# A change to a kernel

A Trainium2 kernel in raw Bass. Each change is traced through the code before it is run; then its result is given, and at the end why.

## The inputs

From the reference program:

~~~python
kernel_name = 'mk_vit_tower_cls_d2_tok_img1024_r4_d69e80'
~~~

The reference program's inputs, by name, type and shape:

~~~text
x: float32 [8, 512, 256, 4]
cls_tok: float32 [1, 1, 256]
L0_tok_weight: float32 [256, 4]
L0_tok_weighted_sum: float32 [256, 256]
L0_attn_sf_w: float32 [256, 256]
L0_attn_sf_b: float32 [256]
L0_attn_mask: float32 [256, 256]
L0_attn_wq: float32 [256, 256]
L0_attn_bq: float32 [256]
L0_attn_wk: float32 [256, 256]
L0_attn_bk: float32 [256]
L0_attn_wv: float32 [256, 256]
L0_attn_bv: float32 [256]
L0_attn_wo: float32 [256, 256]
L0_attn_bo: float32 [256]
L0_attn_ff1_w: float32 [1024, 256]
L0_attn_ff1_b: float32 [1024]
L0_attn_ff2_w: float32 [256, 1024]
L0_attn_ff2_b: float32 [256]
L0_attn_g1: float32 [256]
L0_attn_b1: float32 [256]
L0_attn_g2: float32 [256]
L0_attn_b2: float32 [256]
L0_attn_g3: float32 [256]
L0_attn_b3: float32 [256]
L0_ffn_w_gate: float32 [704, 256]
L0_ffn_w_up: float32 [704, 256]
L0_ffn_w_down: float32 [256, 704]
L1_attn_w_in: float32 [1024, 256]
L1_attn_b_in: float32 [1024]
L1_attn_w_conv: float32 [512, 1, 4]
L1_attn_b_conv: float32 [512]
L1_attn_w_xproj: float32 [32, 512]
L1_attn_w_dt: float32 [16, 512]
L1_attn_b_dt: float32 [16]
L1_attn_w_out: float32 [256, 512]
L1_ffn_W_qkv: float32 [256, 768]
L1_ffn_b_qkv: float32 [768]
L1_ffn_W_gate: float32 [256, 8]
L1_ffn_b_gate: float32 [8]
L1_ffn_W_experts: float32 [8, 256, 256]
L1_ffn_b_experts: float32 [8, 256]
~~~

## The kernel

This version passes the check below. Parts that the changes do not touch are left out, as marked.

~~~python
import concourse.bass as bass
from concourse import mybir
from contextlib import ExitStack
import numpy as np
FP32 = mybir.dt.float32
BF16 = mybir.dt.bfloat16
U32 = mybir.dt.uint32
ALU = mybir.AluOpType
ACT = mybir.ActivationFunctionType
AX = mybir.AxisListType.X
P = 128
B, S, D, DP1 = 8, 512, 256, 4
KD = D // P
NH, HD = 16, 16
# ... lines 15 to 18 left out
E = 8
TB = S // P
# ... lines 21 to 43 left out
def past(eng, sem, value):
    if not isinstance(value, int) or value > 0:
        eng.wait_ge(sem, value)
class Chain:
    def __init__(self, eng, sem, base=0):
        self.eng, self.sem, self.base, self.n = eng, sem, base, 0
# ... lines 50 to 61 left out
    def sb(self, name, shape, dt=FP32):
        return self.ctx.enter_context(self.nc.sbuf_tensor(f"{self.name}_{name}", shape, dt))
    def sem(self, name):
        self.used.append(self.nc.alloc_semaphore(f"{self.name}_{name}"))
        return self.used[-1]
# ... lines 67 to 74 left out
def col(env, name, k=0):
# ... lines 76 to 79 left out
        self.region, self.sem, self.at, self.loads = region, sem, 0, []
# ... lines 81 to 110 left out
def pass_constants(nc, env, io):
    a = Area(nc, "const")
    with a.ctx:
# ... lines 114 to 117 left out
        def _(sp):
# ... lines 119 to 121 left out
            sp.dma_start(env.h[0:B, 0, :], io["cls_tok"][0].to_broadcast([B, D])).then_inc(s_in, 16)
# ... lines 123 to 136 left out
def pass_tokens(nc, env, io):
    a = Area(nc, "tok")
    KT = DP1 * KD
    ps = env.ps
    with a.ctx:
# ... lines 142 to 163 left out
        def _(sp):
            load_weight(sp, wsT[:, :, :], io["wsT"], s_w)
            sp.dma_start(wd[:, :, :], io["wdT"].rearrange("d o -> (d o)").rearrange("(a n) -> a n", a=1)
                         .to_broadcast([P, DP1 * D]).rearrange("p (d o) -> p d o", d=DP1)).then_inc(s_w, 16)
# ... lines 168 to 171 left out
            for s, u, n in looped_tiles(sp):
                if known(s) == 0:
                    continue
                for half, used in enumerate((s_tok0, s_tok)):
                    if known(s) >= 3:
                        sp.wait_ge(used, s - 2)
                    ks = slice(half * KT // 2, (half + 1) * KT // 2)
                    sp.dma_start(xin[:, u, ks, :], io["xk"][s - 1, :, ks, :]).then_inc(s_xin[2 * half + u], 16)
# ... lines 180 to 255 left out
        def _(dve):
# ... lines 257 to 271 left out
            for s, u, n in looped_tiles(dve, 5):
# ... lines 273 to 282 left out
                nc.vector.tensor_scalar(x0[:, u, :], env.h[:, s, :], mv[:, u, 0:1], rs[:, u, 0:1],
                                        ALU.subtract, ALU.mult).then_inc(s_x0, 1)
# ... lines 285 to 290 left out
class Norm:
    def __init__(self, nc, env, a):
        self.nc, self.env = nc, env
# ... lines 294 to 301 left out
        nc, env = self.nc, self.env
# ... lines 303 to 309 left out
        nc, env = self.nc, self.env
# ... lines 311 to 314 left out
    def apply(self, dve, src, s, u, s_T):
# ... lines 316 to 318 left out
        self.nc.vector.tensor_scalar(self.z[:, u, :], src, self.mv[:, u, 0:1], self.rs[:, u:u + 1],
                                     ALU.subtract, ALU.mult).then_inc(self.s_z, 1)
QK_W = 4 * P
SLOTS = 6
RUNS = ((0, 3), (3, 2), (5, 1))
HG = 4
NG = NH // HG
HALF = NH // 2
# ... lines 327 to 330 left out
def load_stacks(sp, io, m, b, qs, ks, sem, runs=RUNS):
    for at, n in runs:
        rows = slice(0, 2 * HD * n, 2) if at == 0 else slice(2 * HD * (at - 3) + 1, 2 * HD * (at - 3 + n), 2)
# ... lines 334 to 337 left out
def pass_qkv(nc, env, io):
    a = Area(nc, "qkv")
    ps = env.ps
    with a.ctx:
# ... lines 342 to 355 left out
        s_took = a.sem("took")
# ... lines 357 to 471 left out
        def _(act):
# ... lines 473 to 498 left out
            def take_class(b):
# ... lines 500 to 503 left out
                nc.scalar.activation(cls_p[:, b % 2, 0, :], ps[0:NH, 6 + b % 2, :], ACT.Relu).then_inc(s_cls, 1)
# ... lines 505 to 513 left out
        def _(pool):
# ... lines 515 to 518 left out
            def class_value():
# ... lines 520 to 522 left out
                pool.sem_inc(s_took, 1)
                ch.link(nc.gpsimd.tensor_copy(v0p[:, 0, :], row))
                pool.sem_inc(s_took, 1)
                ch.link(nc.gpsimd.tensor_tensor(v0r[:, :], row, v0p[:, 0, :], ALU.subtract))
                pool.sem_inc(s_took, 1)
                ch.link(nc.gpsimd.tensor_copy(v0p[:, 1, :], v0r[:, :]))
                pool.sem_inc(s_took, 1)
                nc.gpsimd.tensor_tensor(v0p[:, 2, :], v0r[:, :], v0p[:, 1, :], ALU.subtract).then_inc(s_v0p, 1)
                pool.wait_ge(s_v0p, 1)
                pool.sem_inc(s_took, 1)
# ... lines 533 to 542 left out
        def _(dve):
# ... lines 544 to 559 left out
            def split(s, u):
                dve.wait_ge(s_p0, s + 1)
                past(dve, s_p2, s - 1)
                nc.vector.tensor_tensor(by_block(rest[:, u, :]), by_block(qkf[:, u, :]), part_of(parts, u, 0), ALU.subtract).then_inc(s_rest, 1)
# ... lines 564 to 573 left out
            def class_part(b, i):
# ... lines 575 to 580 left out
                if i == 0:
                    nc.vector.tensor_tensor(rest_c, whole, part[:, 0, :], ALU.subtract).then_inc(c_cls, 1)
                elif i == 1:
                    nc.vector.tensor_copy(part[:, 1, :], rest_c).then_inc(c_cls, 1)
                else:
                    nc.vector.tensor_tensor(part[:, 2, :], rest_c, part[:, 1, :], ALU.subtract).then_inc(s_clsp, 1)
# ... lines 587 to 613 left out
        self.qs, self.ks = (area.sb(f"{m}{n}", [HD * SLOTS, HALF, S], BF16) for m in ("qs", "ks"))
# ... lines 615 to 619 left out
        at, f = self.n * HALF * (HD + 1), HALF * (HD + 1)
        sp.dma_start(self.v[:, :, :], io["v_all"][bass.ds(1 + TB * b, TB), :, at:at + f].rearrange("n p f -> p n f"))\
            .then_inc(self.s_values, 16)
class Causal:
    def __init__(self, nc):
        self.area = Area(nc, "first")
        self.s_stacks, self.s_values, self.s_cls = (self.area.sems(n, 2) for n in ("stacks", "values", "cls"))
        self.s_const = self.area.sem("const")
    def reserve(self):
        self.first = Half(self.area, 0, self.s_stacks[0], self.s_values[0])
# ... lines 630 to 635 left out
        for at, n in runs:
# ... lines 637 to 643 left out
        for at, n in RUNS:
# ... lines 645 to 648 left out
def pass_causal(nc, env, io):
    a = Area(nc, "causal")
    ps = env.ps
    R = HD * SLOTS
    with a.ctx:
# ... lines 654 to 665 left out
        s_sc, s_relu, s_p = (a.sems(n, HG) for n in ("sc", "relu", "p"))
        s_pv, s_ctxs, s_t, s_o, c_dve = (a.sem(n) for n in ("pv", "ctxs", "t", "o", "c_dve"))
        block = a.block()
        STEPS = NG * TB
        def bank_of(q, j):
            return BANKS[(HG * q + j) % len(BANKS)]
        def weighed(j, kt):
            at = kt * S - kt * (kt - 1) // 2 * P
            return w[:, j, at:at + S - kt * P]
        @block.sync
        def _(sp):
# ... lines 677 to 680 left out
            for b in range(1, B):
                if b >= 2:
                    sp.wait_ge(s_pv, STEPS * (b - 2) + TB * (NG - 1) + 1)
                ahead.load_class(sp, io, b)
                for half in range(2):
                    sp.wait_ge(s_sc[HG - 1], STEPS * (b - 1) + STEPS // 2 * (half + 1))
                    halves[half].load_stacks(sp, io, b)
                    sp.wait_ge(s_pv, STEPS * (b - 1) + STEPS // 2 * (half + 1))
                    halves[half].load_values(sp, io, b)
        @block.tensor
        def _(pe):
# ... lines 692 to 697 left out
            def scores(b, g, kt):
# ... lines 699 to 702 left out
                for j in range(HG):
                    last_q, last_j = divmod(HG * q + j - len(BANKS), HG)
                    past(pe, s_p[last_j] if last_j % 2 else s_relu[last_j], last_q + 1)
                    nc.tensor.matmul(ps[:, bank_of(q, j), kt * P:S], halves[half].ks[:, hh + j, kt * P:(kt + 1) * P],
                                     halves[half].qs[:, hh + j, kt * P:S], start=True, stop=True).then_inc(s_sc[j], 1)
# ... lines 708 to 716 left out
            def values(b, g, kt):
                q = STEPS * b + TB * g + kt
                half, hh = g // 2, HG * (g % 2)
                bank = 4 + g % 2
                for j in range(HG):
                    pe.wait_ge(s_p[j], q + 1)
                    last = nc.tensor.matmul(ps[2 * HD * j:2 * HD * j + HD + 1, bank, kt * P:S],
                                            halves[half].v[:, kt, (hh + j) * (HD + 1):(hh + j + 1) * (HD + 1)],
                                            weighed(j, kt), start=False, stop=(kt == TB - 1),
                                            skip_group_check=True, tile_position=(0, 2 * HD * j))
                last.then_inc(s_pv, 1)
# ... lines 728 to 753 left out
        def _(act):
            def weigh(b, g, kt):
                q = STEPS * b + TB * g + kt
                for j in (0, 2):
                    act.wait_ge(s_sc[j], q + 1)
                    past(act, s_pv, q - TB + 1)
                    nc.scalar.activation(weighed(j, kt), ps[:, bank_of(q, j), kt * P:S], ACT.Relu).then_inc(s_relu[j], 1)
            def take(b, g):
                n = NG * b + g
                act.wait_ge(s_pv, TB * (n + 1))
# ... lines 764 to 774 left out
        def _(pool):
            pool.wait_ge(s_const, CONSTS)
            for b in range(0, B):
                for g in range(NG):
                    for kt in range(TB):
                        for j in (0, 2):
                            pool.wait_ge(s_relu[j], STEPS * b + TB * g + kt + 1)
                            nc.gpsimd.tensor_tensor(weighed(j, kt)[:, 0:P], weighed(j, kt)[:, 0:P], causal[:, 0:P],
                                                    ALU.mult).then_inc(s_p[j], 1)
        @block.vector
        def _(dve):
# ... lines 786 to 788 left out
            dve.sem_inc(s_prod, 1)
# ... lines 790 to 795 left out
            def weigh(b, g, kt):
                q = STEPS * b + TB * g + kt
                for j in (1, 3):
                    dve.wait_ge(s_sc[j], q + 1)
                    past(dve, s_pv, q - TB + 1)
                    nc.vector.scalar_tensor_tensor(weighed(j, kt), ps[:, bank_of(q, j), kt * P:S], 0.0,
                                                   causal[:, 0:S - kt * P], ALU.max, ALU.mult).then_inc(s_p[j], 1)
            def divide(b, g):
# ... lines 804 to 811 left out
                nc.vector.tensor_tensor(o.rearrange("p t (j d) -> p t j d", d=HD), sums[:, :, :, 0:HD],
                                        den[:, 1, :, :].rearrange("p t (j a) -> p t j a", a=1)
                                        .to_broadcast([P, TB, HG, HD]), ALU.mult).then_inc(s_o, 1)
# ... lines 815 to 839 left out
def round_blocks(nc, rows, done):
    for q in rows:
        q.ch.did(nc.vector.tensor_reduce(q.top, q.x_blocks, AX, ALU.max, apply_absolute_value=True))
# ... lines 843 to 863 left out
    for q, sem in zip(rows, done):
        q.ch.wait()
        nc.vector.tensor_tensor(q.val, q.val, q.spacing, ALU.subtract).then_inc(sem, 1)
# ... lines 867 to 879 left out
        q.ch.did(nc.vector.tensor_reduce(q.top, q.x_blocks, AX, ALU.max, apply_absolute_value=True))
# ... lines 881 to 889 left out
    for q, sem in zip(rows, masked):
        q.ch.wait()
        nc.vector.tensor_scalar(q.spacing.bitcast(U32), q.val.bitcast(U32), 0x7F800000, None, ALU.bitwise_and).then_inc(sem, 1)
def snap_blocks(dve, nc, rows, gaps, done):
    for q, (sem, value) in zip(rows, gaps):
        dve.wait_ge(sem, value)
        q.ch.did(nc.vector.scalar_tensor_tensor(q.val, q.gap, MAGIC, q.val, ALU.add, ALU.add))
    for q, sem in zip(rows, done):
        q.ch.wait()
        nc.vector.scalar_tensor_tensor(q.val, q.val, MAGIC, q.gap, ALU.subtract, ALU.subtract).then_inc(sem, 1)
# ... lines 900 to 902 left out
    ps = env.ps
# ... lines 904 to 1063 left out
def pass_fp4(nc, env, io):
    a = Area(nc, "fp4")
    ps = env.ps
    GW = I4 // 2
    T_Z, G0, U0, T_H, DN = 0, 1, 3, 5, 7
    with a.ctx:
# ... lines 1070 to 1098 left out
        def _(sp):
# ... lines 1100 to 1105 left out
            for i in range(3):
                sp.dma_start(runs[:, i * n:(i + 1) * n, :], zero.to_broadcast([P, n, BLANK * D])).then_inc(env.s_blank_z, 16)
# ... lines 1108 to 1246 left out
        def _(dve):
# ... lines 1248 to 1270 left out
            for s, u, n in tiles():
# ... lines 1272 to 1277 left out
                qs, masked, gaps, done = zip(*rows)
# ... lines 1279 to 1295 left out
def pass_ssm_in(nc, env, io):
    a = Area(nc, "ssm")
    ps = env.ps
    X0, Z16, T0, PR = 0, 4, 5, 7
    H = DC - 1
    with a.ctx:
# ... lines 1302 to 1355 left out
        def _(pe):
            pre.wait(pe)
            def turn(b):
                w = width(b)
                for t in range(1 if w == B else TB):
                    s = 0 if w == B else 1 + TB * b + t
                    bank = T0 if w == B else T0 + (1 + t) % 2
# ... lines 1363 to 1403 left out
        def _(act):
            pre.wait(act)
            def take_zT(b):
                n = b + 1
                w = width(b)
                for t in range(1 if w == B else TB):
                    s = 0 if w == B else 1 + TB * b + t
                    bank = T0 if w == B else T0 + (1 + t) % 2
# ... lines 1412 to 1462 left out
        def _(dve):
# ... lines 1464 to 1500 left out
            dve.sem_inc(s_xb0, 1)
# ... lines 1502 to 1515 left out
def pass_experts(nc, env, io):
    a = Area(nc, "moe")
    ps = env.ps
# ... lines 1519 to 1525 left out
    with a.ctx:
# ... lines 1527 to 1537 left out
        w_b = flat_x[:, 6 * S * 2:6 * S * 2 + B * D].rearrange("p (b d) -> p b d", b=B)
# ... lines 1539 to 1564 left out
        after = room.rearrange("p a t -> p (a t)")[0:1, 0:2 * NSLOT * E].rearrange("p (n j e) -> p n j e", n=2, e=E)
# ... lines 1566 to 1585 left out
        s_u, s_e, s_l, s_m, s_a, s_ys, s_y0, s_h0, s_mm, s_h, c_dve = (
            a.sem(n) for n in ("u", "e", "l", "m", "a", "ysc", "y0s", "h0", "mm", "h", "c_dve"))
# ... lines 1588 to 1590 left out
        s_T, s_zT, s_g, s_mx, s_ex, s_qk, s_v, s_p0, s_rest, s_p1, s_p2, s_va = (
            a.sem(n) for n in ("T", "zTs", "gs", "mx", "exs", "qk", "vs", "p0", "rests", "p1", "p2", "va"))
# ... lines 1593 to 1611 left out
        def _(sp):
# ... lines 1613 to 1640 left out
            for j in range(NSLOT):
# ... lines 1642 to 1649 left out
                sp.dma_start(zs[j % NY], io["sorted"][bass.ds(row, P), :]).then_inc(s_zs[j % NY], 16)
            for j in range(NSLOT - LAST, NSLOT):
                row = sp.value_load(slot_row[0:1, j:j + 1], min_val=0, max_val=ROWS - P)
                sp.wait_ge(s_y, j + 1)
                sp.dma_start(io["sorted"][bass.ds(row, P), :], y[j % NY]).then_inc(s_last, 16)
# ... lines 1655 to 1660 left out
        def _(pe):
# ... lines 1662 to 1671 left out
            def carry(p):
# ... lines 1673 to 1679 left out
                last.then_inc(s_mm, 1)
# ... lines 1681 to 1806 left out
        def _(act):
# ... lines 1808 to 1812 left out
            nc.scalar.activation(t[:, EX, :], t[:, ABS, :], ACT.Exp, scale=-1.0).then_inc(s_e, 1)
# ... lines 1814 to 1816 left out
            nc.scalar.activation(t[:, AA, :], t[:, M, :], ACT.Exp, scale=-1.0).then_inc(s_a, 1)
# ... lines 1818 to 1861 left out
            act.wait_ge(s_mx, 1)
            nc.scalar.activation(ex[:, :, :], ex[:, :, :], ACT.Exp).then_inc(s_ex, 1)
            act.wait_ge(s_slots, 1)
            for j in range(NSLOT):
                e = act.value_load(slot_e[0:1, j:j + 1], min_val=0, max_val=E - 1)
                past(act, s_dM, j - NW + 1)
                nc.scalar.copy(w_now[:, j % NW, :, :].rearrange("p k d -> p (k d)"),
                               we[:, bass.ds(e, 1), :].rearrange("p a f -> p (a f)")).then_inc(s_dW, 1)
        @block.gpsimd
        def _(pool):
            nc.gpsimd.memset(no[:, :], 0.0)
            def deviation(p):
# ... lines 1874 to 1880 left out
                nc.gpsimd.tensor_tensor(nm[:, u, 0:w], no[:, :].to_broadcast([P, w]), nm[:, u, 0:w], ALU.subtract).then_inc(s_rs, 1)
# ... lines 1882 to 1904 left out
            for j in range(NSLOT - LAST):
                row = pool.value_load(slot_row[0:1, j:j + 1], min_val=0, max_val=ROWS - P)
                pool.wait_ge(s_y, j + 1)
                nc.gpsimd.dma_start(io["sorted"][bass.ds(row, P), :], y[j % NY]).then_inc(s_yout[j % NY], 16)
# ... lines 1909 to 1911 left out
        def _(dve):
# ... lines 1913 to 1949 left out
            def carried(p):
                dve.wait_ge(s_mm, p + 1)
# ... lines 1952 to 1998 left out
            def keep_class():
                dve.wait_ge(s_q0, 1)
                nc.vector.tensor_tensor(env.qk0[:, :, :], ps[:, QK[0], :].rearrange("p (n t) -> p n t", t=P)[:, :, 0:B],
                                        bias_4[:, :].rearrange("p (n a) -> p n a", a=1).to_broadcast([P, 4, B]), ALU.add)\
                    .then_inc(s_kq0, 1)
                dve.wait_ge(s_kq0, 1)
                for k in range(KD):
                    for w in range(2):
                        last = nc.vector.tensor_tensor(
                            kq[:, k, w, :, :], env.head_mask[:, k, :].rearrange("p (a h) -> p a h", a=1).to_broadcast([P, B, NH]),
                            env.qk0[:, 2 - 2 * w + k, :].rearrange("p (b a) -> p b a", a=1).to_broadcast([P, B, NH]), ALU.mult)
# ... lines 2010 to 2015 left out
            def slots():
# ... lines 2017 to 2019 left out
                ch.link(nc.vector.tensor_tensor(n, ps[0:1, CN, 0:E], base[0:1, :], ALU.subtract))
                ch.link(nc.vector.tensor_tensor(full[:, :, :], n.rearrange("p (e a) -> p e a", a=1).to_broadcast([1, E, NT]),
                                                steps[0:1, :].rearrange("p (a i) -> p a i", a=1).to_broadcast([1, E, NT]),
                                                ALU.is_gt))
                ch.link(nc.vector.tensor_reduce(t, full[:, :, :], AX, ALU.add))
                ch.link(nc.vector.tensor_tensor(order[:, :, :], t.rearrange("p (a e) -> p a e", a=1).to_broadcast([1, E, E]),
                                                upto[0:1, :].rearrange("p (i e) -> p i e", i=E), ALU.mult))
                ch.link(nc.vector.tensor_reduce(last, order[:, :, :], AX, ALU.add))
                ch.link(nc.vector.tensor_tensor(after[:, 0, :, :],
                                                number[0:1, :].rearrange("p (j a) -> p j a", a=1).to_broadcast([1, NSLOT, E]),
                                                last.rearrange("p (a e) -> p a e", a=1).to_broadcast([1, NSLOT, E]), ALU.is_ge))
                ch.did(nc.vector.tensor_reduce(slot_f[:, 0, :], after[:, 0, :, :], AX, ALU.add))
                ch.link(nc.vector.tensor_tensor(after[:, 1, :, :], after[:, 0, :, :],
                                                t.rearrange("p (a e) -> p a e", a=1).to_broadcast([1, NSLOT, E]), ALU.mult))
                ch.link(nc.vector.tensor_reduce(slot_f[:, 1, :], after[:, 1, :, :], AX, ALU.add))
                ch.did(nc.vector.tensor_scalar(slot_e[:, :], slot_f[:, 0, :], float(E - 1), None, ALU.min))
                ch.link(nc.vector.scalar_tensor_tensor(slot_f[:, 2, :], slot_f[:, 0, :], float(CAP // P), slot_f[:, 1, :],
                                                       ALU.mult, ALU.subtract))
# ... lines 2038 to 2040 left out
            def weigh():
                nc.vector.tensor_tensor(ex[:, :, :], top[:, :, :], top[:, :, 0:1].to_broadcast([P, NT, E]), ALU.subtract).then_inc(s_mx, 1)
                ch = Chain(dve, s_n, 1)
                dve.wait_ge(s_ex, 1)
                ch.link(nc.vector.tensor_reduce(total[:, :], ex[:, :, :], AX, ALU.add))
                ch.link(nc.vector.reciprocal(share[:, :], total[:, :]))
                nc.vector.tensor_tensor(gates[:, :, :], ex[:, :, 0:2],
                                        share[:, :].rearrange("p (s a) -> p s a", a=1).to_broadcast([P, NT, 2]), ALU.mult)
# ... lines 2049 to 2052 left out
            def result(j):
# ... lines 2054 to 2058 left out
                nc.vector.tensor_tensor(y[j % NY], ps[:, D_Y[j % 2], 0:D],
                                        b_rep[:, bass.ds(e, 1), :].rearrange("p a d -> p (a d)"), ALU.add).then_inc(s_y, 1)
# ... lines 2061 to 2089 left out
UNITS = 2 * B
MAXIMA = 4 * HALF
VW = HALF * (HD + 1)
LOADED = STACKS + 16
class Heads:
    def __init__(self, env, keep):
        rows = HD * SLOTS + 3
        self.qs = env.o.bitcast(BF16)[0:rows, 0:NT - 1, :].rearrange("p (a h) t -> p a h t", a=4)
        self.ks = env.x.bitcast(BF16)[0:rows, 0:NT - 1, :].rearrange("p (a h) t -> p a h t", a=4)
        early, at = env.early[1], 0
        self.v = early[:, at:at + 4 * TB * VW].rearrange("p (a t f) -> p a t f", a=4, t=TB)
        at += 4 * TB * VW
        self.room = early[:, at:at + 3 * S].rearrange("p (a t) -> p a t", t=S)
        at += 3 * S
        self.v0 = early[0:B, at:at + 2 * VW]
        at += 2 * VW
        self.own = early[0:HALF, at:at + VW].rearrange("h (g d) -> h g d", d=HD + 1)
        self.end = at + VW
        self.s_load, self.s_w = keep.sems("load", 4), keep.sem("heads_w")
    def load(self, sp, io, b, half, buf):
        load_stacks(sp, io, half, b, self.qs[:, buf, :, :], self.ks[:, buf, :, :], self.s_load[buf])
        sp.dma_start(self.v[:, buf, :, :], io["v_all"][bass.ds(1 + TB * b, TB), :, half * VW:(half + 1) * VW]
                     .rearrange("n p f -> p n f")).then_inc(self.s_load[buf], 16)
    def load_piece(self, sp, io, b, half, buf, i):
        if i < len(RUNS):
            load_stacks(sp, io, half, b, self.qs[:, buf, :, :], self.ks[:, buf, :, :], self.s_load[buf], RUNS[i:i + 1])
        else:
            sp.dma_start(self.v[:, buf, :, :], io["v_all"][1 + TB * b:1 + TB * (b + 1), :, half * VW:(half + 1) * VW]
                         .rearrange("n p f -> p n f")).then_inc(self.s_load[buf], 16)
# ... lines 2119 to 2121 left out
class Slot:
    def __init__(self, s, i=None):
        self.s, self.i = s, i
    def has(self, k):
        return self.i is not None or 0 <= self.s - k < UNITS
    def follows(self):
        return self.i is not None or self.s >= 3
    def n(self, k):
        return self.s - k if self.i is None else 4 * self.i + (self.s - k)
    def b(self, k):
        return (self.s - k) // 2 if self.i is None else 2 * self.i + (self.s - k) // 2
    def half(self, k):
        return (self.s - k) % 2
    def buf(self, k):
        return (self.s - k) % 4
# ... lines 2137 to 2141 left out
def pass_attend(nc, env, io):
    a = Area(nc, "attend")
    ps = env.ps
    R = HD * SLOTS
    CR, KR, NR = 72, 96, 104
    SPLIT = slice(KR, NR + HALF)
    GROUPS = ((0, 3), (32, 2), (64, 1))
    RING = 3
    SC, MX, CTX, MISC = 0, RING, 2 * RING, 2 * RING + 1
    with a.ctx:
# ... lines 2152 to 2158 stand in the diff
        v0r = a.sb("v0r", [B, 2 * VW])
        prod = a.sb("prod", [P, KD, B])
        own_s = a.sb("own_s", [HALF, 2, B])
        mx = a.sb("mx", [P, TB, HALF])
        mm = a.sb("mm", [P, TB, HALF])
        side = a.sb("side", [P, TB, P])
# ... lines 2165 to 2175 left out
        cls = a.sb("cls", [B, D])
        ctx, turned = room[:, 0:2, :], room[:, 2, :]
        den = a.sb("den", [P, TB, HG])
        o = a.sb("o", [P, 2, TB, HG * HD])
# ... lines 2180 to 2185 stand in the diff
        s_sc, s_p = (a.sems(n, HG) for n in ("sc", "p"))
        land = env.early[0][:, 0:8 * D].rearrange("p (n d) -> p n d", n=8)
        s_land, s_e, s_e1 = a.sems("land", 8), a.sem("e"), a.sem("e1")
        s_pv, s_ctxs, s_t, s_n, s_o, c_max, c_cls, c_div, s_cw, s_took, s_zero, s_cls, s_out, c_parts = (
            a.sem(n) for n in ("pv", "ctxs", "t", "n", "os", "c_max", "c_cls", "c_div", "cws", "took", "zero",
# ... lines 2191 to 2196 stand in the diff
                sp.wait_ge(s_o, NG * b + NG)
                sp.sem_inc(s_took, 1)
                sp.dma_start(io["out"][bass.ds(b, 1), 1:S + 1, :].rearrange("a (t p) d -> p (a t) d", p=P),
                             env.h[:, bass.ds(1 + TB * b, TB), :]).then_inc(s_out, 16)
            def class_rows():
# ... lines 2202 to 2213 left out
                for at, n in GROUPS:
# ... lines 2215 to 2225 left out
            for x in slots():
                if x.has(1):
                    u = x.half(1)
                    sp.wait_ge(s_np, x.n(1) + 1)
                    past(sp, s_pv, STEPS * (x.n(1) - 1))
                    sp.sem_inc(s_took, 1)
                    for c in range(3):
                        sp.dma_start(qs[R + c:R + c + 1, x.buf(1), :, :], nparts[NR:NR + HALF, c, :]).then_inc(s_nmd[u], 16)
                if x.has(2) and (x.i is not None or x.s + 2 < UNITS):
                    sp.wait_ge(s_pv, STEPS * (x.n(2) + 1))
                    sp.sem_inc(s_took, 1)
                    heads.load(sp, io, x.b(-2), x.half(2), x.buf(2))
                if x.has(1):
                    sp.wait_ge(s_oc, x.n(1) + 1)
                    sp.sem_inc(s_took, 1)
                    sp.dma_start(io["o_cls"][bass.ds(x.b(1), 1), u * HALF * HD:(u + 1) * HALF * HD],
# ... lines 2242 to 2251 left out
        def _(pe):
# ... lines 2253 to 2256 left out
                                            env.head_mask[:, m, half * HALF:(half + 1) * HALF], prod[:, m, :],
                                            start=(m == 0), stop=(m == KD - 1))
            last.then_inc(s_self, 1)
            def max_scores(x, h, t):
# ... lines 2261 to 2268 stand in the diff
                    if x.i is None and x.s == 2:
                        pe.wait_ge(s_one, 1)
                    pe.wait_ge(s_nmd[x.half(2)], 48 * (x.b(2) + 1))
                g, kt = k // TB, k % TB
# ... lines 2273 to 2280 stand in the diff
                g, kt = k // TB, k % TB
                if kt == 0:
                    if n == 0 and g == 0:
                        pe.wait_ge(s_vb, 112)
                    if g == 0:
                        pe.wait_ge(s_cwp, n + 1)
                    past(pe, s_ctxs, 2 * n + g)
                    nc.tensor.matmul(ps[:, CTX, :], vb[:, b, half, 2 * HD * HG * g:2 * HD * HG * (g + 1)],
                                     cwp[:, half, :], start=True, stop=False, skip_group_check=True)
            def values(n, half, buf, k):
                g, kt = k // TB, k % TB
                for j in range(HG):
# ... lines 2293 to 2299 stand in the diff
                pe.wait_ge(s_ctxs, group + 1)
                past(pe, before, count)
                for t in range(TB):
                    last = nc.tensor.transpose(ps[:, MISC, t * P:(t + 1) * P], ctx[:, parity, t * P:(t + 1) * P],
                                               env.ident[:, :])
                last.then_inc(s_t, 1)
            def side_work(x, k):
                c = x.n(1)
                if k == 1 and x.has(1):
                    pe.wait_ge(s_nm, c + 1)
                    past(pe, s_oc, c)
                    past(pe, s_n, 2 * x.n(2) - 1)
                    for t in range(TB):
                        last = nc.tensor.transpose(ps[:, MISC, t * P:(t + 1) * P], side[:, t, :], env.ident[:, :])
                    last.then_inc(s_A, 1)
                if k == 2 and x.follows():
                    turn(2 * x.n(2) - 1, 1, *((s_AT, c + 1) if x.has(1) else (s_oc, UNITS)))
                if k == 4 and x.has(1):
                    pe.wait_ge(s_P, c + 1)
                    past(pe, s_n, 2 * x.n(2))
                    pe.sem_inc(s_took, 1)
# ... lines 2321 to 2324 left out
                if k == 5 and x.has(1):
                    pe.wait_ge(s_PT, c + 1)
                    pe.sem_inc(s_took, 1)
                    for t in range(TB):
                        last = nc.tensor.matmul(ps[0:HALF, MISC, 0:VW], pT[:, t, :], v[:, x.buf(1), t, :],
                                                start=(t == 0), stop=(t == TB - 1))
                    last.then_inc(s_C, 1)
                if k == 6 and x.has(2):
                    turn(2 * x.n(2), 0, *((s_t2, c + 1) if x.has(1) else (s_n, 2 * x.n(2))))
                if k == 7 and x.has(1):
                    pe.wait_ge(s_t2, c + 1)
                    past(pe, s_n, 2 * x.n(2) + 1)
                    pe.sem_inc(s_took, 1)
                    nc.tensor.matmul(ps[0:1, MISC, 0:VW], env.ones[0:HALF, 0:1], t1[:, 1, :, :].rearrange("h g d -> h (g d)"),
                                     start=True, stop=True).then_inc(s_D, 1)
# ... lines 2340 to 2359 stand in the diff
        def _(act):
            def take(group, parity):
                act.wait_ge(s_pv, TB * (group + 1))
                past(act, s_t, group - 1)
                nc.scalar.copy(ctx[:, parity, :], ps[:, CTX, :]).then_inc(s_ctxs, 1)
            def class_work(x, k):
                c, u = x.n(1), x.half(1)
                if k == 1 and x.has(1):
# ... lines 2368 to 2370 left out
                if k == 2 and x.has(1):
                    act.wait_ge(s_AT, c + 1)
                    past(act, s_cwp, c)
                    nc.scalar.activation(cw[:, :], turned[0:CR, :], ACT.Exp)
                    nc.scalar.activation(cwp[:, u, :], turned[0:CR, :], ACT.Exp).then_inc(s_cw, 1)
                if k == 3 and x.has(1):
# ... lines 2377 to 2379 left out
                    nc.scalar.activation(m1[:, 3:4], own_s[:, u, bass.ds(x.b(1), 1)], ACT.Exp, bias=m1[:, 2:3])\
                        .then_inc(s_ps, 1)
                    nc.scalar.activation(pc[:, :], turned[KR:KR + HALF, :], ACT.Exp, bias=m1[:, 2:3]).then_inc(s_P, 1)
            for x in slots():
                c, u = x.n(1), x.half(1)
                for k in range(STEPS):
# ... lines 2386 to 2392 stand in the diff
                            if j == 3 and k == 4:
                                take(2 * x.n(2), 0)
# ... lines 2395 to 2401 stand in the diff
                    if k == 4 and x.has(1):
                        act.wait_ge(s_B, c + 1)
                        past(act, s_C, c)
                        nc.scalar.copy(pT[:, :, :], ps[:, MISC, 0:TB * HALF].rearrange("p (t h) -> p t h", h=HALF))\
# ... lines 2406 to 2408 left out
        def _(pool):
            def add(group, parity, b, g):
                pool.wait_ge(s_n, group + 1)
                pool.wait_ge(s_e, TB * (b + 1))
                pool.sem_inc(s_took, 1)
                rows = bass.ds(1 + TB * b, TB)
                hs = env.h[:, rows, HG * HD * g:HG * HD * (g + 1)]
                nc.gpsimd.tensor_tensor(hs, hs, o[:, parity, :, :], ALU.add).then_inc(s_o, 1)
            def parts(x):
# ... lines 2418 to 2423 left out
                pool.sem_inc(s_took, 1)
# ... lines 2425 to 2427 left out
                ch.link(nc.gpsimd.tensor_tensor(rest, minus, p[0], ALU.subtract))
                pool.sem_inc(s_took, 1)
                ch.link(nc.gpsimd.tensor_copy(p[1], rest))
                nc.gpsimd.tensor_tensor(p[2], rest, p[1], ALU.subtract).then_inc(s_np, 1)
                pool.wait_ge(s_np, c + 1)
                pool.sem_inc(s_took, 1)
            def class_weights(x):
# ... lines 2435 to 2437 left out
                pool.sem_inc(s_took, 1)
                ch.link(nc.gpsimd.tensor_tensor(cw[:, :], cw[:, :], cwp[:, u, :], ALU.subtract))
                pool.sem_inc(s_took, 1)
                ch.link(nc.gpsimd.tensor_copy(cwp[32:64, u, :], cw[32:64, :]))
                pool.sem_inc(s_took, 1)
                ch.link(nc.gpsimd.tensor_copy(cw1[64:CR, :], cw[64:CR, :]))
                pool.sem_inc(s_took, 1)
# ... lines 2445 to 2450 stand in the diff
                past(pool, s_e, i - 3)
                for j in range(2):
                    at = 2 * (i % 4) + j
                    nc.gpsimd.indirect_dma_start(land[:, at, :], None, io["sorted"],
                                                 bass.IndirectOffsetOnAxis(ap=env.pos[:, s, j:j + 1], axis=0))\
                        .then_inc(s_land[at], 16)
            def combine(i):
# ... lines 2458 to 2461 left out
                pool.sem_inc(s_took, 1)
                ch.link(nc.gpsimd.tensor_tensor(land[:, at:at + 2, :], land[:, at:at + 2, :],
                                                env.gates[:, s, :].rearrange("p (j a) -> p j a", a=1).to_broadcast([P, 2, D]),
                                                ALU.mult))
                pool.sem_inc(s_took, 1)
                ch.link(nc.gpsimd.tensor_tensor(env.h[:, s, :], env.h[:, s, :], land[:, at, :], ALU.add))
                pool.sem_inc(s_took, 1)
# ... lines 2469 to 2471 left out
            pool.sem_inc(s_took, 1)
            ch.link(nc.gpsimd.tensor_copy(v0p[:, 0, :], v0))
            pool.sem_inc(s_took, 1)
            ch.link(nc.gpsimd.tensor_tensor(v0r[:, :], v0, v0p[:, 0, :], ALU.subtract))
            pool.sem_inc(s_took, 1)
            ch.link(nc.gpsimd.tensor_copy(v0p[:, 1, :], v0r[:, :]))
            pool.sem_inc(s_took, 1)
            nc.gpsimd.tensor_tensor(v0p[:, 2, :], v0r[:, :], v0p[:, 1, :], ALU.subtract).then_inc(s_v0p, 1)
            pool.wait_ge(s_v0p, 1)
            pool.sem_inc(s_took, 1)
            nc.gpsimd.memset(vb[:, :, :, :], 0.0).then_inc(s_zero, 1)
# ... lines 2483 to 2488 stand in the diff
                for i in owed:
                    fetch(i)
                if x.follows():
                    add(2 * x.n(2) - 1, 1, x.b(3), 2 * x.half(3) + 1)
                for i in owed:
                    if x.follows():
                        pool.wait_ge(s_o, 2 * x.n(2))
                    elif x.s == 0:
                        pool.wait_ge(s_one, 1)
                    past(pool, s_e, i)
                    pool.sem_inc(s_took, 1)
                    combine(i)
                pool.wait_ge(s_e, min(2 * x.s + 2, NT))
                pool.sem_inc(s_took, 1)
                if x.has(2):
                    add(2 * x.n(2), 0, x.b(2), 2 * x.half(2))
            end = Slot(UNITS - 1)
            add(2 * UNITS - 1, 1, end.b(0), 2 * end.half(0) + 1)
        @block.vector
        def _(dve):
            nc.vector.memset(side[:, :, :], 0.0)
# ... lines 2510 to 2512 left out
            def largest(x):
                unit = x.n(0)
                dve.wait_ge(s_mx, MAXIMA * (unit + 1))
                past(dve, s_A, unit)
                rows = bass.ds(TB * x.b(0), TB)
                at = E + x.half(0) * HALF
                env.take_wait_dve()
# ... lines 2520 to 2532 stand in the diff
                ch = Chain(dve, c_cls, CL * c)
                dve.wait_ge(s_AT, c + 1)
                past(dve, s_P, c)
                ch.link(nc.vector.reduce_max(m1[:, 0:1], turned[KR:KR + HALF, :], AX))
                ch.link(nc.vector.tensor_tensor(m1[:, 1:2], m1[:, 0:1], own_s[:, x.half(1), bass.ds(x.b(1), 1)], ALU.max))
# ... lines 2538 to 2550 left out
            def class_divide(x):
# ... lines 2552 to 2557 left out
                nc.vector.tensor_tensor(oc[:, :, :], row[:, :, 0:HD],
                                        rc[:, :].rearrange("p (h a) -> p h a", a=1).to_broadcast([1, HALF, HD]),
                                        ALU.mult).then_inc(s_oc, 1)
            def divide(group, parity):
                dve.wait_ge(s_t, group + 1)
                past(dve, s_o, group - 1)
                sums = ps[:, MISC, :].rearrange("p (t j d) -> p t j d", j=HG, d=2 * HD)
                nc.vector.reciprocal(den[:, :, :], sums[:, :, :, HD:HD + 1].rearrange("p t j d -> p t (j d)")).then_inc(c_div, 1)
                dve.wait_ge(c_div, group + 1)
                nc.vector.tensor_tensor(o[:, parity, :, :].rearrange("p t (j d) -> p t j d", d=HD), sums[:, :, :, 0:HD],
                                        den[:, :, :].rearrange("p t (j a) -> p t j a", a=1)
                                        .to_broadcast([P, TB, HG, HD]), ALU.mult).then_inc(s_n, 1)
            for x in slots():
                for k in range(STEPS):
                    for t in range(TB):
                        if t == 1 and k == 2 and x.has(1):
                            class_max(x)
                        if t == 1 and k == 3 and x.follows():
                            divide(2 * x.n(2) - 1, 1)
                        if t == 3 and k == 5 and x.has(1):
                            class_own(x)
                        if t == 3 and k == 6 and x.has(2):
# ... lines 2580 to 2588 stand in the diff
            divide(2 * UNITS - 1, 1)
            dve.wait_ge(s_clsin, 16)
            dve.wait_ge(s_e, NT)
            env.take_wait_dve()
# ... lines 2593 to 2595 left out
def build(nc, io):
    keep = Area(nc, "keep")
    with keep.ctx:
        env = Lasting()
        env.h = keep.sb("h", [P, NT, D])
        env.x = keep.sb("x", [P, NT, D])
        env.o = keep.sb("o", [P, NT, D])
        env.ident = keep.sb("ident", [P, P])
        env.cols = keep.sb("cols", [P, NCOLS])
        env.ones = keep.sb("ones", [P, P])
        env.mhalf = keep.sb("mhalf", [P, 1])
        env.eps = keep.sb("eps", [P, 1])
        env.qk0 = keep.sb("qk0", [P, 4, B])
        env.kbd = keep.sb("kbd", [P, KD, NH])
        env.head_mask = keep.sb("head_mask", [P, KD, NH])
        env.gap = keep.sb("gap", [P, 1])
        env.ps = keep.ctx.enter_context(nc.psum_tensor("ps", [P, 8, 512], FP32))
        env.gap_pool = keep.sb("gap_pool", [P, 1])
# ... lines 2614 to 2617 left out
        env.take_wait_dve, env.take_wait_pool = take_wait_dve, take_wait_pool
        env.early = [keep.sb("early0", [P, 6400]), keep.sb("early1", [P, 5400])]
        env.ahead = {}
        for name, region in (("qkv", 0), ("mlp", 1), ("fp4", 0), ("ssm", 1), ("scan", 1), ("moe", 0)):
            env.ahead[name] = Ahead(env.early[region], keep.sem(f"w_{name}"))
# ... lines 2623 to 2638 left out
        at = w.at
        for e in range(E):
            w.matrix(io["W_experts"][e])
        w.we = env.early[0][:, at:w.at].rearrange("p (e f) -> p e f", e=E)
        w.b_g, w.b_v, w.route = w.row(io["b_gate"]), w.row(io["b_v1"]), w.row(io["route"])
        w.tri = w.rows(io["tri"])
        at = w.at
        env.pos = env.early[0][:, at:at + 2 * NT].bitcast(U32).rearrange("p (s j) -> p s j", j=2)
        env.gates = env.early[0][:, at + 2 * NT:at + 4 * NT].rearrange("p (s j) -> p s j", j=2)
        env.heads = Heads(env, keep)
        env.cs = env.early[1][:, env.heads.end:env.heads.end + (NT - 1) * GC].rearrange("p (n c) -> p n c", c=GC)
        env.s_blank, env.s_blank_z = keep.sem("blank"), keep.sem("blank_z")
        env.planes = env.x.rearrange("p n d -> p (n d)")[:, BLANK * D:BLANK * D + 5 * SEQ].rearrange("p (n t) -> p n t", n=5)
        for step in PASSES:
# ... lines 2653 to 2658 left out
            elif step is not pass_causal:
                step(nc, env, io)
PASSES = [pass_constants, pass_tokens, pass_qkv, pass_causal, pass_mlp, pass_fp4, pass_ssm_in, pass_experts, pass_attend]
def kernel(**inputs):
# ... lines 2663 to 2674 left out
    sent = {
# ... lines 2676 to 2679 left out
        "head_mask": by_element(_np.kron(_np.eye(NH, dtype=_np.float32), _np.ones((1, HD), _np.float32))).T,
        "row_pick": _np.kron(_np.eye(P, B, dtype=_np.float32), _np.ones((1, NH), _np.float32)),
        "own": _np.kron(_np.eye(NH, dtype=_np.float32), _np.ones((1, HD + 1), _np.float32)),
# ... lines 2683 to 2732 left out
def scratch(nc, io):
    io["qk_parts"] = nc.dram_tensor("qk_parts", (2, SLOTS, P, NT, P), BF16, kind="Internal").ap()
    io["v_all"] = nc.dram_tensor("v_all", (NT, P, NH * (HD + 1)), FP32, kind="Internal").ap()
# ... lines 2736 to 2741 left out
~~~

## The check

Each version is built for the chip and then run in the instruction-level simulator with its race detector on. The run must end, and the outputs must be finite and agree with the reference within bounds. A version can fail by a data race, a semaphore race, a deadlock, NaN or inf, wrong values, a read of memory that it has not written, or a refusal by the build. The simulator fills memory that was never written with NaN and refuses most reads of bytes that still belong to an earlier tile. The race detector takes semaphore waits and drains, with what follows from them, as order. Queue order serves between TensorE's matmuls and transposes, except in the row-tile case below; on another engine it does not order a compute instruction's write after an earlier compute instruction's read, whatever the distance. It also counts as data races, when nothing orders them, two engines on one PSUM bank and 32-partition quadrant, reads included; two matmuls from different row tiles of one tiling mode into one bank and quadrant; and two Pool instructions in which different Q7 cores both read or both write the same 16 partitions, the cores being counted from each operand's start partition. A wait on an engine's compute instruction covers its earlier compute instructions. Most reads of SBUF or PSUM bytes last written under another tensor's name are refused, padding included.

## Change 1, to the kernel above

~~~diff
--- before.py
+++ after.py
@@ -2152,7 +2152,8 @@
         heads = env.heads
         qs, ks, v, room, v0, own = heads.qs, heads.ks, heads.v, heads.room, heads.v0, heads.own
         s_load, s_w = heads.s_load, heads.s_w
-        w = a.sb("w", [P, HG, 2, S])
+        w_a = a.sb("w", [P, HG, 2, S])
+        w_b = env.early[0][:, 8 * D:8 * D + HG * 2 * S].rearrange("p (j u t) -> p j u t", j=HG, u=2)
         vbd = a.sb("vbd", [HALF, B, 2, HALF, HD + 1])
         vb = a.sb("vb", [CR, B, 2, HALF * 2 * HD], BF16)
         v0p = a.sb("v0p", [B, 3, 2 * VW], BF16)
@@ -2180,6 +2181,7 @@
         s_one, s_prod, s_self, s_vb, s_diag, s_clsin, s_v0p, c_v0, s_cwp, c_cw = (
             a.sem(n) for n in ("one", "prods", "self", "vbs", "diag", "clsin", "v0ps", "c_v0", "cwps", "c_cw"))
         s_nmd = a.sems("nmd", 2)
+        s_mm = a.sem("mm")
         s_msc, s_mx, s_nm, s_A, s_AT, s_np, s_D1, s_P, s_ps, s_B, s_PT, s_C, s_t2, s_D, s_oc, s_oo = (
             a.sem(n) for n in ("msc", "mxs", "nm", "A", "AT", "np", "D1", "P", "pss", "B", "PT", "C", "t2", "D",
                                "ocs", "oo"))
@@ -2191,6 +2193,8 @@
                                "cls", "out", "c_parts"))
         block = a.block()
         STEPS = 2 * TB
+        def weighed(j, k):
+            return (w_a, w_b)[k // 2 % 2][:, j, k % 2, :]
         @block.sync
         def _(sp):
             def store(b):
@@ -2261,8 +2265,15 @@
                 i = TB * h + t
                 if i == 0:
                     pe.wait_ge(s_load[x.buf(0)], LOADED * (x.turn(0) + 1))
-                past(pe, s_mx, MAXIMA * x.n(0) + (i - RING + 1 if i >= RING else (-1, 0, 0)[i]))
-                nc.tensor.matmul(ps[:, MX + i % RING, :], qs[0:R, x.buf(0), h, t * P:(t + 1) * P], ks[0:R, x.buf(0), h, :],
+                if x.s < 2:
+                    at = MAXIMA * x.s + i
+                    past(pe, s_mx, (at - 2 * RING) // 2 * 2 + 2)
+                    bank = at % (2 * RING)
+                else:
+                    first = (60, 60, 64) if x.s == 2 else [MAXIMA * x.n(0) + n for n in (-1, 0, -2)]
+                    past(pe, s_mx, MAXIMA * x.n(0) + i - RING + 1 if i >= RING else first[i])
+                    bank = MX + (i + 1) % RING
+                nc.tensor.matmul(ps[:, bank, :], qs[0:R, x.buf(0), h, t * P:(t + 1) * P], ks[0:R, x.buf(0), h, :],
                                  start=True, stop=True).then_inc(s_msc, 1)
             def scores(x, k, j):
                 if k == 0 and j == 0:
@@ -2273,8 +2284,10 @@
                 i = HG * k + j
                 if i >= RING:
                     pe.wait_ge(s_p[(i - RING) % HG], STEPS * x.n(2) + (i - RING) // HG + 1)
+                elif x.s == 2:
+                    pe.wait_ge(s_mx, (62, 62, 64)[i])
                 else:
-                    past(pe, s_p[(2, 3, 1)[i]], STEPS * x.n(2))
+                    pe.wait_ge(s_p[(2, 3, 1)[i]], STEPS * x.n(2))
                 nc.tensor.matmul(ps[:, SC + i % RING, :], ks[:, x.buf(2), HG * g + j, kt * P:(kt + 1) * P],
                                  qs[:, x.buf(2), HG * g + j, :], start=True, stop=True).then_inc(s_sc[j], 1)
             def class_values(n, b, half, k):
@@ -2293,7 +2306,7 @@
                     pe.wait_ge(s_p[j], STEPS * n + k + 1)
                     last = nc.tensor.matmul(ps[2 * HD * j:2 * HD * j + HD + 1, CTX, :],
                                             v[:, buf, kt, (HG * g + j) * (HD + 1):(HG * g + j + 1) * (HD + 1)],
-                                            w[:, j, kt % 2, :], start=False, stop=(kt == TB - 1),
+                                            weighed(j, k), start=False, stop=(kt == TB - 1),
                                             skip_group_check=True, tile_position=(0, 2 * HD * j))
                 last.then_inc(s_pv, 1)
             def turn(group, parity, before, count):
@@ -2340,20 +2353,23 @@
             for x in slots():
                 for k in range(STEPS):
                     for j in range(HG):
-                        if j == 1 and k and x.has(2):
-                            class_values(x.n(2), x.b(2), x.half(2), k - 1)
                         if j == (2 if k % TB == 1 else 1):
                             side_work(x, k)
-                        if j == 3:
+                        if j == 1 and k % TB == 2 and x.has(2):
+                            class_values(x.n(2), x.b(2), x.half(2), k - 2)
+                        if j == 3 and k % 2 == 0:
                             if k and x.has(2):
+                                values(x.n(2), x.half(2), x.buf(2), k - 2)
                                 values(x.n(2), x.half(2), x.buf(2), k - 1)
                             if k == 0 and x.follows():
+                                values(x.n(3), x.half(3), x.buf(3), STEPS - 2)
                                 values(x.n(3), x.half(3), x.buf(3), STEPS - 1)
                         if x.has(0):
                             max_scores(x, k, j)
                         if x.has(2):
                             scores(x, k, j)
             end = Slot(UNITS - 1)
+            values(end.n(0), end.half(0), end.buf(0), STEPS - 2)
             values(end.n(0), end.half(0), end.buf(0), STEPS - 1)
             turn(2 * UNITS - 1, 1, s_n, 2 * UNITS - 1)
         @block.scalar
@@ -2386,7 +2402,7 @@
                     kt = k % TB
                     if x.has(2):
                         q = STEPS * x.n(2) + k
-                        past(act, s_pv, q - 1)
+                        past(act, s_pv, q - 3)
                         for j in range(HG):
                             if j == 3 and k == 0 and x.follows():
                                 take(2 * x.n(2) - 1, 1)
@@ -2395,7 +2411,7 @@
                             if j == 3:
                                 class_work(x, k)
                             act.wait_ge(s_sc[j], q + 1)
-                            nc.scalar.activation(w[:, j, kt % 2, :], ps[:, SC + (HG * k + j) % RING, :], ACT.Exp)\
+                            nc.scalar.activation(weighed(j, k), ps[:, SC + (HG * k + j) % RING, :], ACT.Exp)\
                                 .then_inc(s_p[j], 1)
                     if not x.has(2):
                         class_work(x, k)
@@ -2445,6 +2461,17 @@
                 nc.gpsimd.tensor_tensor(cwp[64:CR, u, :], cw[64:CR, :], cw1[64:CR, :], ALU.subtract).then_inc(s_cwp, 1)
                 pool.wait_ge(s_cwp, c + 1)
                 pool.sem_inc(s_took, 1)
+            def class_sides(x):
+                pool.wait_ge(s_mm, x.n(1) + 1)
+                pool.sem_inc(s_took, 1)
+                rows = bass.ds(TB * x.b(1), TB)
+                at = E + x.half(1) * HALF
+                for r, n in GROUPS:
+                    last = nc.gpsimd.tensor_tensor(
+                        side[:, :, r:r + HALF * n].rearrange("p t (a h) -> p t a h", a=n),
+                        env.cs[:, rows, at:at + HALF].rearrange("p t (a h) -> p t a h", a=1).to_broadcast([P, TB, n, HALF]),
+                        mm[:, :, :].rearrange("p t (a h) -> p t a h", a=1).to_broadcast([P, TB, n, HALF]), ALU.subtract)
+                last.then_inc(s_nm, 1)
             ORDER = list(range(1, NT)) + [0]
             def fetch(i):
                 s = ORDER[i]
@@ -2483,6 +2510,7 @@
             nc.gpsimd.memset(ks[R:R + 3, :, :, :], 1.0).then_inc(s_one, 1)
             for x in slots():
                 if x.has(1):
+                    class_sides(x)
                     parts(x)
                     class_weights(x)
                 owed = [i for i in (2 * x.s, 2 * x.s + 1) if i < NT]
@@ -2520,13 +2548,8 @@
                 nc.vector.tensor_tensor(mm[:, :, :], mx[:, :, :], env.cs[:, rows, at:at + HALF], ALU.max).then_inc(c_max, 1)
                 dve.wait_ge(c_max, unit + 1)
                 env.take_wait_dve()
-                for r, n in GROUPS:
-                    nc.vector.tensor_tensor(
-                        side[:, :, r:r + HALF * n].rearrange("p t (a h) -> p t a h", a=n),
-                        env.cs[:, rows, at:at + HALF].rearrange("p t (a h) -> p t a h", a=1).to_broadcast([P, TB, n, HALF]),
-                        mm[:, :, :].rearrange("p t (a h) -> p t a h", a=1).to_broadcast([P, TB, n, HALF]), ALU.subtract)
                 nc.vector.tensor_scalar(side[:, :, NR:NR + HALF], mm[:, :, :], -1.0, None, ALU.mult)
-                nc.vector.tensor_copy(side[:, :, KR:KR + HALF], env.cs[:, rows, NH + at:NH + at + HALF]).then_inc(s_nm, 1)
+                nc.vector.tensor_copy(side[:, :, KR:KR + HALF], env.cs[:, rows, NH + at:NH + at + HALF]).then_inc(s_mm, 1)
             CL = 2 + 1 + 1
             def class_max(x):
                 c = x.n(1)
@@ -2580,9 +2603,15 @@
                             divide(2 * x.n(2), 0)
                         if t == 3 and k == 7 and x.has(1):
                             class_divide(x)
-                        if x.has(0):
+                        at = TB * k + t
+                        if x.s < 2:
+                            if t % 2:
+                                dve.wait_ge(s_msc, MAXIMA * x.n(0) + at + 1)
+                                bank = (MAXIMA * x.s + at - 1) % (2 * RING)
+                                nc.vector.tensor_reduce(mx[:, t - 1:t + 1, k], ps[:, bank:bank + 2, :], AX, ALU.max).then_inc(s_mx, 2)
+                        elif x.has(0):
                             dve.wait_ge(s_msc, MAXIMA * x.n(0) + TB * k + t + 1)
-                            nc.vector.tensor_reduce(mx[:, t, k:k + 1], ps[:, MX + (TB * k + t) % RING, :], AX, ALU.max)\
+                            nc.vector.tensor_reduce(mx[:, t, k:k + 1], ps[:, MX + (at + 1) % RING, :], AX, ALU.max)\
                                 .then_inc(s_mx, 1)
                 if x.has(0):
                     largest(x)
~~~

### Trace

1. The diff, in order.
 - `w` becomes `w_a` (own tensor) plus `w_b`, a view of `env.early[0]` columns 2048 to 6144.
 - New semaphore `s_mm`; new helper `weighed(j, k)`.
 - `max_scores`: slots 0 and 1 ring over banks 0-5, later slots over 3-5 shifted by one.
 - `scores`: first three waits at slot 2 go to `s_mx`.
 - `values` reads `weighed`; values are issued in pairs on even k; `class_values` moves to k = 2 and 6, after `side_work`.
 - ACT: wait becomes `q - 3`, output `weighed`.
 - Pool gains `class_sides`; DVE `largest` loses those subtractions and signals `s_mm`; `s_nm` moves to Pool.
 - DVE maxima: slots 0 and 1 reduce two banks at once and add 2 to `s_mx`.

2. Slot kinds. Does `x.s < 2` ever hold in a symbolic slot? Pool builds `owed` from `2 * x.s` against `NT` and waits on `min(2 * x.s + 2, NT)`, which is right only with unrolled slots, so s runs 0 to 17 with `x.i` None. UNITS = 16, STEPS = 8, MAXIMA = 32.

3. Ring of six. At at = 4 and 5 the wait value is 0, at 6 and 7 it is 2, at 8 it is 4. Bank at % 6 was last read by the pair holding at - 6; at 7 (bank 1) needs pair 0,1, count 2. At 63 the bank is 3 and the value is (57)//2*2+2 = 58, which covers the pair 56,57. DVE at odd t waits `s_msc` of at + 1 and reads banks (at-1)%6 and the next: 0-1, 2-3 or 4-5, never past 5. Output `mx[:, t-1:t+1, k]` is [P,2] for input [P,2,512]. The shapes match.

4. Change of ring at slot 2. Maxima 58 to 63 sit in banks 4,5,0,1,2,3. New maximum 0 goes to bank 4, needing 58: value 60. Maximum 1 to bank 5, needing 59: 60. Maximum 2 to bank 3, needing 63: 64. Maximum 3 returns to bank 4 with 64+3-3+1 = 65, the first reduce of unit 2. Scores 0,1,2 take banks 0,1,2, needing 60,61,62: values 62,62,64. All exact.

5. Slots 3 on. Bank 3 + (i+1)%3: i = 0 follows i = 30 (value 32n-1), i = 1 follows 31 (32n), i = 2 follows 29 (32n-2). The DVE reads `MX + (at + 1) % RING`, the same bank. Scores now use `wait_ge` with 8·n(2), at least 8, so no zero wait is involved.

6. Banks 0-2 are now written at the start of slot 0. Is anybody else still reading there? The self-score product that ends in `s_self` is issued just before, and its bank and reader stand in left-out lines. Nothing printed puts it in 0-2; MISC is free then as well. Not decidable from the print.

7. Weight buffers. k//2%2 and k%2 give four places: a0,a1,b0,b1 for k = 0..3, and again for 4..7. ACT at q overwrites what q-4 left and waits `s_pv` ≥ q-3, exactly values q-4 finished. k = 7 to the next unit's k = 0 keeps period four, since 8 is a multiple of 4.

8. Can the pairing lock up? PE at even k, j = 3 issues values k-2 and k-1, before scores (k,3). Values k-1 need ACT's step k-1 complete, whose scores are all issued. ACT at k needs values k-4, and at k+1 values k-3; both were issued at step k-2. `take(2n-1, 1)` at k = 0, j = 3 needs 8n, met by values 6 and 7 issued at k = 0, j = 3 before scores (0,3). `take(2n, 0)` at k = 4, j = 3 needs 8n+4: values 2 and 3 are issued there. No cycle. After the last slot both 6 and 7 of unit 15 are issued, and slot 17 has had 4 and 5 at k = 6.

9. CTX. `class_values` with argument 0 at k = 2, j = 1 starts the group; values 0,1 follow at j = 3. It waits `s_ctxs` ≥ 2n, the take at k = 0. Argument 4 at k = 6 waits 2n+1, the take at k = 4. Arguments 1-3, 5 and 6 did nothing, as the body is under `kt == 0`. `start=True` still precedes every `start=False` write. The `cwp` half it reads is next written by ACT after `s_AT` of a later slot, which follows from PE's `s_A`, issued after the read. Turns at k = 2 and 6 now precede the class values, but read `ctx` in SBUF and write MISC, so no conflict appears.

10. `class_sides`. Pool waits `s_mm` ≥ c+1, raised by DVE's last copy, which covers the `mm` write, the negation and the initial memset of `side`. Pool writes columns 0-23, 32-47, 64-71; DVE writes 96-111. PE waits `s_nm` from Pool's last subtraction, hence sees both. Is `mm` overwritten under Pool's reads? The next `largest` waits `s_A` ≥ unit, and that transpose waited on `s_nm` of the same unit. The same chain covers PE's reads of `side`.

11. Pool cores. All operands of `class_sides` start at partition 0. `parts` that follows uses operands starting at 104, but needs the transposed `side`, so it lies behind `s_nm`, `s_A` and `s_AT`. Before it, `class_weights` ends in a wait on `s_cwp`, combines are linked, and `add` starts at 0. The memset at partition 96 is waited for through `s_one` in slot 0. Pool touches only SBUF, as the Trainium skill's PSUM page demands.

12. Pool lateness. PE at k = 1 of slot s needs Pool through slot s-1, whose last `add` waits on DVE's divide at k = 6 of slot s-1, fed by PE's turn at k = 6. All of that lies in the previous slot; no cycle.

13. `w_b` columns 2048 to 6144 of 6400. `land` ends at 2048, so no overlap. `env.pos` and `env.gates` take 4·33 = 132 columns at `w.at`, after eight expert matrices of 512 (4096), rows and `tri`. What comes before the experts is in left-out lines, so whether that start reaches 6144 stays open. If below, ACT would overwrite offsets that Pool still gathers by. Heads and `cs` are in region 1.

14. `then_inc(s_mx, 2)` on a Vector instruction. The Trainium skill's overview says compute semaphores increment by 1; no printed check refuses 2, though, and waits in slots 0 and 1 are even. The name `mm` for both a tensor and a semaphore has a precedent in `cls`.

15. Weighing. Every traceable ring, buffer and handover closes. The riskiest new access is ACT's write to `w_b`: against values it is closed by `past(act, s_pv, q - 3)`, and against `pos` it rests on an unprinted offset. The self-score bank and the increment of 2 are smaller doubts. The forecast is a pass.

Verdict before the run: it passes the check (chance of passing: 75 in 100).

### Result

The version passed the check.

## Why change 1 passed

A near version failed with a data race:

~~~text
PsumBankConflict: PSUM bank conflict (core 0): DVE READ(ps) and the earlier PE WRITE(ps) both use PSUM bank 3, partitions 0-31, and nothing orders them: the earlier instruction is PE instruction #5031 and engine DVE is only synchronized with PE instructions through #5030.
Prior Instruction I-25251 :  PE Matmult wait:S[attend_mxs]>=58 out=[dt.float32@ps_set+1536:[[4096, 128], [1, 512]]] in=[dt.bfloat16@keep_x_set+8192:[[16896, 96], [1, 512]], dt.bfloat16@keep_o_set+8192:[[16896, 96], [1, 128]]] start_tensor_calc=True stop_tensor_calc=True tile_size=(128, 128) tile_position=(0, 0)  update:S[attend_msc]++1
[cut]
~~~

From that version to this one:

~~~diff
--- before.py
+++ after.py
@@ -2271,7 +2271,7 @@
                     bank = at % (2 * RING)
                 else:
-                    first = (58, 60, 60) if x.s == 2 else [MAXIMA * x.n(0) + n for n in (-2, -1, 0)]
+                    first = (60, 60, 64) if x.s == 2 else [MAXIMA * x.n(0) + n for n in (-1, 0, -2)]
                     past(pe, s_mx, MAXIMA * x.n(0) + i - RING + 1 if i >= RING else first[i])
-                    bank = MX + i % RING
+                    bank = MX + (i + 1) % RING
                 nc.tensor.matmul(ps[:, bank, :], qs[0:R, x.buf(0), h, t * P:(t + 1) * P], ks[0:R, x.buf(0), h, :],
                                  start=True, stop=True).then_inc(s_msc, 1)
@@ -2612,5 +2612,5 @@
                         elif x.has(0):
                             dve.wait_ge(s_msc, MAXIMA * x.n(0) + TB * k + t + 1)
-                            nc.vector.tensor_reduce(mx[:, t, k:k + 1], ps[:, MX + (TB * k + t) % RING, :], AX, ALU.max)\
+                            nc.vector.tensor_reduce(mx[:, t, k:k + 1], ps[:, MX + (at + 1) % RING, :], AX, ALU.max)\
                                 .then_inc(s_mx, 1)
                 if x.has(0):
~~~

Leaving the six-bank ring at slot 2 is the place most easily broken. In slots 0 and 1, `bank = at % (2 * RING)` puts maxima 58 to 63 in banks 4, 5, 0, 1, 2, 3. Bank 3 therefore holds the last of them, which the DVE reads with maximum 62; only then does `s_mx` reach 64.

This version's `bank = MX + (i + 1) % RING` sends the first three maxima of slot 2 to banks 4, 5, 3, with waits (60, 60, 64). Banks 4 and 5 need the reduction of pair 58, 59, count 60. Bank 3 needs 64. The DVE uses the same shifted index, and scores into banks 0, 1, 2 wait for 62, 62, 64.

The near version sent maximum 0 of slot 2 to bank 3 after 58. Its message names that matmul: `wait:S[attend_mxs]>=58`, output `ps_set+1536`, which is 3 × 512. The DVE read it clashes with is likely the reduction of pair 62, 63 over banks 2 and 3; the cut message does not print it. The rule is in the task's check and in the PSUM skill page: two engines on one bank and quadrant need an order between them. The pass proves nothing about silicon.

On a chip. No chip run of this version is shown, and a pass in the simulator leaves that open.

The trace in hindsight. The forecast was right. Step 4 decided it: it places maximum 63 in bank 3 and finds 64 in front of the next write there. Its waits 60, 60, 64, then 65, and the score waits 62, 62, 64 recount correctly, as do step 5's 32n-1, 32n and 32n-2.

Step 6 (the self-score bank), step 11 ("uses operands starting at 104" for `parts`) and step 13 (where `env.pos` starts) rest on left-out lines; the printed `SPLIT` starts at 96, but its use is not shown. The run found no fault in these places and accepted the increment of 2 in step 14. It settles them for the simulator only.

To carry over. When a PSUM bank ring changes size or phase partway through a kernel, list which item each bank held last and, with reads done in pairs, check that the first write to each bank under the new ring waits for the count of the whole pair.
